# A change to a kernel

A Trainium2 kernel in raw Bass. Each change is traced through the code before it is run; then its result is given, and at the end why.

## The inputs

From the reference program:

~~~python
kernel_name = 'mk_decoder_postln_d2_seqx_r4_c2bcc1'
~~~

The reference program's inputs, by name, type and shape:

~~~text
x: float32 [2, 1024, 256]
ctx_768: float32 [2, 64, 192]
mask_1x1xSxS2_bk0: bool [1, 1, 1024, 64]
L0_attn_Wq: float32 [256, 256]
L0_attn_Wk: float32 [256, 256]
L0_attn_Wv: float32 [256, 256]
L0_attn_Wo: float32 [256, 256]
L0_attn_bo: float32 [256]
L0_xattn_W_d2v: float32 [256, 192]
L0_xattn_b_d2v: float32 [256]
L0_xattn_W_img: float32 [256, 256]
L0_xattn_b_img: float32 [256]
L0_xattn_W_txt: float32 [256, 256]
L0_xattn_b_txt: float32 [256]
L0_xattn_W_att0: float32 [128, 256]
L0_xattn_b_att0: float32 [128]
L0_xattn_W_att1: float32 [128, 256]
L0_xattn_b_att1: float32 [128]
L0_xattn_W_f1: float32 [1024, 512]
L0_xattn_b_f1: float32 [1024]
L0_xattn_W_f2: float32 [256, 1024]
L0_xattn_b_f2: float32 [256]
L0_ffn_router_W: float32 [256, 8]
L0_ffn_router_b: float32 [8]
L0_ffn_W1: float32 [8, 256, 1024]
L0_ffn_b1: float32 [8, 1024]
L0_ffn_W2: float32 [8, 1024, 256]
L0_ffn_b2: float32 [8, 256]
L1_attn_W_Q: float32 [256, 256]
L1_attn_W_K: float32 [256, 256]
L1_attn_W_V: float32 [256, 256]
L1_xattn_ln_gamma: float32 [256]
L1_xattn_ln_beta: float32 [256]
L1_xattn_Wq: float32 [256, 1024]
L1_xattn_Wkv: float32 [192, 2048]
L1_xattn_Wo: float32 [1024, 256]
L1_xattn_bo: float32 [256]
L1_ffn_w1_w: float32 [1024, 256]
L1_ffn_w1_s: float32 [1024]
L1_ffn_w2_w: float32 [1024, 256]
L1_ffn_w2_s: float32 [1024]
L1_ffn_h1_w: float32 [1024, 1024]
L1_ffn_h1_s: float32 [1024]
L1_ffn_h2_w: float32 [1024, 1024]
L1_ffn_h2_s: float32 [1024]
L1_ffn_w3_w: float32 [256, 1024]
L1_ffn_w3_s: float32 [256]
~~~

## The kernel

This version passes the check below. Parts that the changes do not touch are left out, as marked.

~~~python
from contextlib import ExitStack
# ... lines 2 to 7 stand in the diff
ALU = mybir.AluOpType
ACT = mybir.ActivationFunctionType
AX = mybir.AxisListType
RMAX = bass.bass_isa.ReduceOp.max
P = 128
B, S, D = 2, 1024, 256
N = B * S
NT = N // P
TB = S // P
KD = D // P
H, DH = 16, 16
SC, DC = 64, 192
FF = 1024
KF = FF // P
NE = 8
NS = 24
# ... lines 24 to 31 left out
class Chain:
    def __init__(self, nc, eng, sem):
        self.eng, self.sem, self.base, self.done = eng, sem, 0, 0
    def __call__(self, ins):
        self.behind(ins, 0)
    def behind(self, ins, later):
        ins.then_inc(self.sem, 1)
        self.done += 1
        self.eng.wait_ge(self.sem, self.base + self.done - later)
    def enter(self, i, per):
        self.before = self.base + self.done
        self.base, self.done, self.per = i * per + self.before, 0, per
    def leave(self, trips):
        assert self.done == self.per, f"the body has {self.done} links, not {self.per}"
        self.base, self.done = self.before + trips * self.per, 0
class Space:
    def __init__(self, nc, at, end):
        self.nc, self.at, self.end = nc, at, end
    def __call__(self, name, shape, dt):
        size = 1
        for n in shape[1:]:
            size *= n
        size *= mybir.dt.size(dt)
        t = self.nc.alloc_sbuf_tensor_at(name, shape, dt, offset=self.at)
        self.at += -(-size // 64) * 64
        assert self.at <= self.end, (name, self.at, self.end)
        return t
class Names:
    pass
def spread(ap, axis, n):
    ap = ap.unsqueeze(axis)
    shape = list(ap.shape)
    shape[axis] = n
    return ap.broadcast_to(shape)
def setup(nc, ctx, m, base):
    s = Space(nc, base, base + 212800)
    m.x = s("x_tok", [P, NT, D], F32)
    big = s.at
    m.big = big
    s.at += 131072
    m.w1e = Space(nc, big, big + 65536)("w1e", [P, NE, KD, FF], F32)
    m.w2e = Space(nc, big + 65536, big + 131072)("w2e", [P, NE, KF, D], F32)
# ... lines 74 to 82 stand in the diff
    m.s3 = s("s3", [P, D], F32)
    m.rb = s("rb", [P, NE], F32)
    m.rw = s("rw", [P, KD, NE], F32)
    m.gb = s("gb", [P, 2, KD], F32)
    m.sc1 = s("sc1", [P, 4, KF], F32)
# ... lines 88 to 94 stand in the diff
    m.hmax = s("hmax", [P, 2, KF, 2], F32)
    m.col = s("col", [P, 16], F32)
    m.bcol = s("bcol", [P, 16], F32)
    m.biasf = s("biasf", [P, 2, KF], F32)
    m.biasq = s("biasq", [P, 2, KF], F32)
    m.avg = s("avg", [P, KD, B], F32)
# ... lines 101 to 106 stand in the diff
    m.bf2 = s("bf2", [P, D], F32)
    m.kvT = s("kvT", [P, 2, B * SC], F32)
    m.kv = s("kv", [SC, 2, B, P], F32)
    m.zero = s("zero", [P, D], F32)
    m.work = s.at
# ... lines 112 to 123 left out
    m.xT = r("xT", [P, KD, N], F32)
    m.scr_b = r.at
def constants(nc, m, g, link):
    link(nc.gpsimd.memset(m.ident[:, :], 0.0))
    link(nc.gpsimd.affine_select(out=m.ident[:, :], in_=m.ident[:, :], compare_op=ALU.not_equal, fill=1.0,
                                 base=0, pattern=[[-1, P]], channel_multiplier=1))
    link(nc.gpsimd.tensor_copy(m.identb[:, :], m.ident[:, :]))
    nc.gpsimd.memset(m.ones[:, :], 1.0).then_inc(m.ones_ready, 1)
    link(nc.gpsimd.memset(m.onesb[:, :], 1.0))
    link(nc.gpsimd.affine_select(out=m.before[:, :], in_=m.onesb[:, :], compare_op=ALU.is_gt, fill=0.0,
                                 base=0, pattern=[[1, P]], channel_multiplier=-1))
# ... lines 135 to 137 left out
    link(nc.gpsimd.affine_select(out=m.tri[:, :, :], in_=m.tri[:, :, :], compare_op=ALU.is_ge, fill=0.0,
                                 base=0, pattern=[[1, H], [-1, H]], channel_multiplier=0))
    link(nc.gpsimd.memset(m.mhalf[:, :], -0.5))
    link(nc.gpsimd.memset(m.rep[:, :], 1.0))
def stage_bits(nc, m, ins):
    sem = m.sem
# ... lines 144 to 171 left out
    with nc.Block() as block:
# ... lines 173 to 188 left out
        def _(act):
# ... lines 190 to 194 left out
            act.dma_start(m.sc1[:, :, :], ins["sc1"]).then_inc(small_loaded, 16)
# ... lines 196 to 199 left out
        def _(g):
# ... lines 201 to 214 left out
            for n in range(3):
                g.wait_ge(col_ready, n + 1)
                nc.gpsimd.partition_all_reduce(m.col[:, 2 * n + 1:2 * n + 2], m.col[:, 2 * n:2 * n + 1],
                                               P, RMAX).then_inc(col_reduced, 1)
        @block.tensor
        def _(pe):
            pe.wait_ge(ones_ready := m.ones_ready, 1)
            pe.wait_ge(sums_ready, 1)
            nc.tensor.matmul(ps_sum[:, 0:8], m.ones[:, :], sums[:, :], start=True, stop=True).then_inc(sums_total, 1)
# ... lines 224 to 314 left out
def moments(nc, v, link, stats, src):
    link(nc.vector.bn_stats(stats[:, 0:6], src))
    v.sem_inc(link.sem, 1)
# ... lines 318 to 322 left out
    for lo in range(step, H, step):
# ... lines 324 to 328 left out
def stage_attn0(nc, m, ins):
    sem = m.sem
# ... lines 331 to 339 left out
    vs = [s(f"a_v{u}", [P, H, H], F32) for u in range(2)]
# ... lines 341 to 351 left out
    stats = [s(f"a_stats{u}", [P, 16], F32) for u in range(2)]
# ... lines 353 to 359 left out
    def first(t):
        return isinstance(t, int) and t == 0
    def last_step(t):
        return isinstance(t, int) and t == NT - 1
    with nc.Block() as block:
        @block.sync
        def _(sp):
            for u in range(2):
                sp.dma_start(xin[u][:, :, :], ins["xT"][u, :, :, :]).then_inc(xT_loaded[u], 16)
# ... lines 369 to 375 left out
        def _(g):
            def normed(t, u):
                g.wait_ge(var_ready, t + 1)
                power(nc, m, stats[u]).then_inc(pow_done, 1)
                g.wait_ge(x1_ready, t + 1)
                nc.gpsimd.tensor_tensor(m.x[:, bass.ds(t, 1), :], x1[u][:, :].unsqueeze(1),
                                        m.bf2[:, :].unsqueeze(1), ALU.add)
# ... lines 383 to 386 left out
        def _(pe):
# ... lines 388 to 394 left out
            def outputs(t, u):
                pe.wait_ge(attn_ready, t + 1)
                for k in range(KD):
                    last = nc.tensor.transpose(bank_t[u][:, k * P:(k + 1) * P],
                                               attn[:, :, :].rearrange("p a b -> p (a b)")[:, k * P:(k + 1) * P],
                                               m.ident[:, :])
                last.then_inc(attn_turned, 1)
                if not first(t):
                    pe.wait_ge(x1T_copied, t)
                pe.wait_ge(attnT_ready, t + 1)
                for k in range(KD):
                    last = nc.tensor.matmul(bank_o[u][:, 0:D], attnT[u][:, k, :], m.wo0[:, k, :],
                                            start=(k == 0), stop=(k == KD - 1))
                last.then_inc(out_done, 1)
# ... lines 409 to 429 left out
        def _(act):
            def prepared(t, u):
                act.wait_ge(qkv_done, t + 1)
                nc.scalar.activation(vs[u][:, :, :].rearrange("p a b -> p (a b)"), bank_v[u][:, 0:D],
                                     ACT.Copy).then_inc(v_copied, 1)
                act.wait_ge(pre_ready, t + 1)
                nc.scalar.activation(qk[u][:, :, :], qk[u][:, :, :], ACT.Exp).then_inc(exp_done, 1)
            def attn_copied(t, u):
                act.wait_ge(attn_turned, t + 1)
                nc.scalar.activation(attnT[u][:, :, :].rearrange("p k n -> p (k n)"), bank_t[u][:, 0:D],
                                     ACT.Copy).then_inc(attnT_ready, 1)
            def x1_copied(t, u):
                act.wait_ge(x1_turned, t + 1)
                nc.scalar.activation(m.xT[:, :, bass.ds(t * P, P)],
                                     bank_o[u][:, D:2 * D].rearrange("p (k n) -> p k n", k=KD),
                                     ACT.Copy).then_inc(x1T_copied, 1)
# ... lines 446 to 451 left out
            act.sem_inc(x1T_copied, 1)
# ... lines 453 to 456 left out
        def _(v):
# ... lines 458 to 468 left out
            def weights(t, u):
# ... lines 470 to 485 left out
                def part(lo, n):
# ... lines 487 to 490 left out
            def weighted(t, u):
                v.wait_ge(v_copied, t + 1)
                def part(lo, n):
# ... lines 494 to 500 left out
                v.sem_inc(attn_ready, 1)
            def summed(t, u):
                v.wait_ge(out_done, t + 1)
                link(V.tensor_tensor(r[:, :].unsqueeze(1), bank_o[u][:, 0:D].unsqueeze(1),
                                     m.x[:, bass.ds(t, 1), :], ALU.add))
                moments(nc, v, link, stats[u], r[:, :])
                V.tensor_scalar(stats[u][:, 8:9], stats[u][:, 7:8], LN_EPS, None, ALU.add).then_inc(var_ready, 1)
            def normalised(t, u):
                v.wait_ge(pow_done, t + 1)
                V.tensor_scalar(x1[u][:, :], r[:, :], stats[u][:, 6:7], stats[u][:, 9:10],
                                ALU.subtract, ALU.mult).then_inc(x1_ready, 1)
# ... lines 512 to 535 left out
def stage_mix(nc, m, ins):
    sem = m.sem
# ... lines 538 to 555 left out
    with nc.Block() as block:
        @block.gpsimd
        def _(g):
            g.wait_ge(amax_ready, 1)
            nc.gpsimd.partition_all_reduce(col[:, 1:2], col[:, 0:1], P, RMAX).then_inc(amax_reduced, 1)
# ... lines 561 to 594 left out
        def _(act):
            with act.Fori(0, JN) as j:
                for l in range(2):
                    for b in range(B):
                        act.wait_ge(sub_ready[b], j * 2 + l + 1)
                        nc.scalar.activation(pr[b][:, :, :], pr[b][:, :, :], ACT.Exp,
                                             scale=1.0 / 16.0).then_inc(exp_done[b], 1)
# ... lines 602 to 661 left out
def stage_bitffn(nc, m, ins):
    sem = m.sem
# ... lines 664 to 670 left out
    at = s("f_at", [P, KD, B], F32)
# ... lines 672 to 674 left out
    with nc.Block() as block:
        @block.gpsimd
        def _(g):
# ... lines 678 to 680 left out
            nc.gpsimd.partition_all_reduce(col[:, 5:6], col[:, 4:5], P, RMAX).then_inc(hmax_reduced, 1)
# ... lines 682 to 700 left out
        def _(v):
# ... lines 702 to 718 left out
            v.sem_inc(h_read, 4)
# ... lines 720 to 759 left out
    stats = [s(f"f_stats{u}", [P, 16], F32) for u in range(2)]
    NG = KF // 2
    def tile(j, b, u):
        return bass.ds(2 * j + b * TB + u, 1)
    with nc.Block() as block:
        @block.tensor
        def _(pe):
            def hidden(j, b, n):
                for f in range(KF):
                    if f % 2 == 0 and not (isinstance(n, int) and n == 0):
                        pe.wait_ge(g_read, (n - 1) * NG + f // 2 + 1)
                    for k in range(KD):
                        last = nc.tensor.matmul(m.banks[f // 2][:, f % 2 * BLK2:(f % 2 + 1) * BLK2],
                                                m.q["f1"][:, k, f * P:(f + 1) * P],
                                                m.qx[:, k, bass.ds(j * BLK2 + b * S, BLK2)],
                                                start=(k == 0), stop=(k == KD - 1))
                    if f % 2:
                        last.then_inc(g_done, 1)
            def turned(n):
                for u in range(2):
                    pe.wait_ge(x2_ready[u], n + 1)
                    for k in range(KD):
                        last = nc.tensor.transpose(m.banks[6 + u][:, k * P:(k + 1) * P],
                                                   x2[u][:, k * P:(k + 1) * P], m.ident[:, :])
                    last.then_inc(x2_turned[u], 1)
            def outputs(b, n):
                pe.wait_ge(qh_ready, n + 1)
                for u in range(2):
                    for k in range(KF):
                        last = nc.tensor.matmul(m.banks[4 + u][:, 0:D], qh[b][:, k, u * P:(u + 1) * P],
                                                m.q["f2"][:, k, :], start=(k == 0), stop=(k == KF - 1))
                    last.then_inc(o_done[u], 1)
# ... lines 792 to 818 left out
        def _(act):
            def hidden(b, n):
                for f in range(KF):
                    if f % 2 == 0:
                        act.wait_ge(g_done, n * NG + f // 2 + 1)
                    last = nc.scalar.activation(ht[b][:, f, :], m.banks[f // 2][:, f % 2 * BLK2:(f % 2 + 1) * BLK2],
                                                ACT.Relu, bias=m.biasq[:, b, f:f + 1], scale=m.rep[:, 0:1])
                    if f % 2:
                        last.then_inc(g_read, 1)
            def copied(n):
                for u in range(2):
                    act.wait_ge(x2_turned[u], n + 1)
                    nc.scalar.activation(x2T[u][:, :, :].rearrange("p k n -> p (k n)"), m.banks[6 + u][:, 0:D],
                                         ACT.Copy).then_inc(x2T_ready[u], 1)
# ... lines 833 to 843 left out
        def _(g):
            with g.Fori(0, J2) as j:
                for b in range(B):
                    for u in range(2):
                        g.wait_ge(var_ready[u], j * B + b + 1)
                        power(nc, m, stats[u]).then_inc(pow_done[u], 1)
# ... lines 850 to 853 left out
        def _(v):
# ... lines 855 to 862 left out
            def summed(j, b, n):
                for u in range(2):
                    v.wait_ge(o_done[u], n + 1)
                    link(nc.vector.scalar_tensor_tensor(r[u][:, :].unsqueeze(1), m.banks[4 + u][:, 0:D].unsqueeze(1),
                                                        m.rep[:, 1:2], m.x[:, tile(j, b, u), :], ALU.mult, ALU.add))
                    moments(nc, v, link, stats[u], r[u][:, :])
                    nc.vector.tensor_scalar(stats[u][:, 8:9], stats[u][:, 7:8], LN_EPS, None,
                                            ALU.add).then_inc(var_ready[u], 1)
            def logits(j, b, n):
# ... lines 872 to 875 left out
            def normalised(n):
                for u in range(2):
                    v.wait_ge(pow_done[u], n + 1)
                    nc.vector.tensor_scalar(x2[u][:, :], r[u][:, :], stats[u][:, 6:7], stats[u][:, 9:10],
                                            ALU.subtract, ALU.mult).then_inc(x2_ready[u], 1)
# ... lines 881 to 903 left out
def stage_route(nc, m, ins):
    sem = m.sem
# ... lines 906 to 925 left out
    with nc.Block() as block:
# ... lines 927 to 930 left out
        def _(g):
# ... lines 932 to 938 left out
            nc.gpsimd.tensor_copy(iota_s[:, :], iota_i[:, NE + NT:NE + NT + NS]).then_inc(iota_ready, 1)
# ... lines 940 to 955 left out
        def _(v):
# ... lines 957 to 960 left out
            V.tensor_tensor(d[:, :, :], m.logits[:, :, :], spread(t16[:, 0, :], 2, NE),
                            ALU.subtract).then_inc(diff_ready, 1)
# ... lines 963 to 993 left out
            V.tensor_copy(m.slot[:, :], t16[:, 3, :]).then_inc(slot_ready, 1)
def stage_experts(nc, m, ins):
    sem = m.sem
# ... lines 997 to 1022 left out
    with nc.Block() as block:
        @block.sync
        def _(sp):
            sp.wait_ge(m.scattered, 16 * NT)
            sp.sem_inc(xs_turned, 2)
            sp.sem_inc(y_ready, 2)
            def rows(n, u):
                sp.wait_ge(xs_turned, n + 1)
                sp.dma_start(xs[u][:, :], m.xs[bass.ds(n * P, P), :]).then_inc(xs_loaded[u], 16)
# ... lines 1032 to 1052 left out
        def _(g):
            g.sem_inc(y_free, 2)
            with g.Fori(0, TRIPS) as i:
                for u in range(2):
                    g.wait_ge(y_ready, 2 * i + u + 3)
                    g.dma_start(m.ys[bass.ds((2 * i + u) * P, P), :], y[u][:, :]).then_inc(y_stored[u], 16)
                for u in range(2):
                    g.wait_ge(y_stored[u], i * 16 + 16)
                    g.sem_inc(y_free, 1)
        @block.tensor
        def _(pe):
# ... lines 1064 to 1068 left out
            def hidden(n, u, e):
                pe.wait_ge(xsT_ready, n + 1)
                for c in range(2):
                    for k in range(KD):
                        last = nc.tensor.matmul(bank_h[u][c][:, :], xsT[u][:, k, :],
                                                m.w1e[:, bass.ds(e, 1), k, c * 512:(c + 1) * 512],
                                                start=(k == 0), stop=(k == KD - 1))
                last.then_inc(h_done, 1)
# ... lines 1077 to 1134 left out
        def _(v):
# ... lines 1136 to 1144 left out
            with v.Fori(0, TRIPS - 1) as i:
                for u in range(2):
                    rows_copied(2 * i + u + 1, 1 - u)
                    output(2 * i + u, u)
# ... lines 1149 to 1162 stand in the diff
    m.wqkv1 = s("wqkv1", [P, KD, 3 * D], F32)
# ... lines 1164 to 1182 stand in the diff
             "probT", "out_done", "out_var", "out_pow", "x5", "x5_turned", "x5_copied", "x5T_copied",
             "y_done", "y_read", "y_var", "y_pow", "y_ready", "y_stored", "y_free")
# ... lines 1185 to 1190 stand in the diff
    xn = x3
    stats = both("stats", [P, 16])
# ... lines 1193 to 1215 stand in the diff
    with nc.Block() as block:
# ... lines 1217 to 1227 stand in the diff
                    sp.dma_start(out[bass.ds(j * P + b * S, P), :], y[b][:, :]).then_inc(q["y_stored"][b], 16)
                for b in range(B):
                    sp.wait_ge(q["y_stored"][b], j * 16 + 16)
                    sp.sem_inc(q["y_free"][b], 1)
        @block.gpsimd
        def _(g):
            def powers(i, name, st):
# ... lines 1235 to 1272 stand in the diff
                pe.wait_ge(m.raws_loaded, 16 * 6)
                for n in range(2):
                    for f in range(KF):
                        c = f % 4 * P
                        for k, rows in ((0, P), (1, DC - P)):
                            last = nc.tensor.matmul(G[2 * n + f // 4][:, c:c + P],
                                                    wkv[0:rows, k, n * FF + f * P:n * FF + (f + 1) * P],
# ... lines 1280 to 1294 left out
            def folded_outputs():
                for b in range(B):
                    for c in range(4):
                        n = 4 + b * 4 + c
                        pe.wait_ge(fold_read, n - 1)
                        for h in range(4 * c, 4 * c + 4):
                            rows = slice(h % 2 * D2, (h % 2 + 1) * D2)
                            lo = h // 2 % 2 * D
# ... lines 1303 to 1307 left out
            def turned(a, src, name, done):
                for b in range(B):
                    pe.wait_ge(q[name][b], a + 1)
                    for k in range(KD):
                        last = nc.tensor.transpose(O[b][:, D + k * P:D + (k + 1) * P],
                                                   src[b][:, k * P:(k + 1) * P], m.ident[:, :])
                    last.then_inc(q[done][b], 1)
            def qkv(a, b):
                pe.wait_ge(q["x3T"][b], a + 1)
                for lo, hi, to in ((0, 2 * D, A[b][0]), (2 * D, 3 * D, A[b][1])):
                    for k in range(KD):
                        last = nc.tensor.matmul(to[:, 0:hi - lo], xT[b][:, k, :], m.wqkv1[:, k, lo:hi],
                                                start=(k == 0), stop=(k == KD - 1))
                last.then_inc(q["qkv_done"][b], 1)
            def scores(a, b):
                pe.wait_ge(q["xnT"][b], a + 1)
                for n in range(2):
                    nc.tensor.matmul(A[b][n][:, :], m.identb[:, :],
                                     m.maskb[:, bass.ds(a, 1), :].broadcast_to([P, 8, SC]),
                                     start=True, stop=False)
                    for k in range(KD):
                        last = nc.tensor.matmul(A[b][n][:, :], xT[b][:, k, :],
                                                m.M[:, b, k, n * 512:(n + 1) * 512],
                                                start=False, stop=(k == KD - 1))
                last.then_inc(q["score_done"][b], 1)
            def turned_probs(a, b):
                pe.wait_ge(q["prob"][b], a + 1)
                for k in range(KF):
                    last = nc.tensor.transpose(A[b][k // 4][:, k % 4 * P:(k % 4 + 1) * P],
                                               pr[b][:, k * P:(k + 1) * P], m.ident[:, :])
                last.then_inc(q["prob_turned"][b], 1)
            def summed(a, b):
                pe.wait_ge(q["probT"][b], a + 1)
                for k in range(KF):
# ... lines 1342 to 1380 stand in the diff
            for b in range(B):
                qkv(0, b)
            folded_queries()
            folded_outputs()
            turned(0, xn, "xn", "xn_turned")
            for b in range(B):
                scores(0, b)
            for b in range(B):
# ... lines 1389 to 1424 stand in the diff
                for b in range(B):
                    act.wait_ge(q["x3_turned"][b], a + 1)
                    nc.scalar.activation(xT[b][:, :, :].rearrange("p k n -> p (k n)"), O[b][:, D:2 * D],
                                         ACT.Copy).then_inc(q["x3T"][b], 1)
            def v_and_exp(a, b):
                act.wait_ge(q["qkv_done"][b], a + 1)
                nc.scalar.activation(vs[b][:, :, :].rearrange("p a b -> p (a b)"), A[b][1][:, 0:D],
                                     ACT.Copy).then_inc(q["v_copied"][b], 1)
                act.wait_ge(q["pre"][b], a + 1)
                nc.scalar.activation(qk[b], qk[b], ACT.Exp).then_inc(q["exp"][b], 1)
            def xn_copied(a):
                for b in range(B):
                    act.wait_ge(q["xn_turned"][b], a + 1)
# ... lines 1438 to 1445 left out
            def probs_copied(a, b):
# ... lines 1447 to 1449 left out
                for n in range(2):
                    last = nc.scalar.activation(pT[:, 4 * n:4 * n + 4, :].rearrange("p k n -> p (k n)"),
                                                A[b][n][:, :], ACT.Copy)
                last.then_inc(q["probT"][b], 1)
# ... lines 1454 to 1473 stand in the diff
                    for c in range(2):
                        last = nc.scalar.activation(t[:, 4 * c:4 * c + 4, :].rearrange("p f c -> p (f c)"),
                                                    G[2 * n + c][:, :], ACT.Copy)
# ... lines 1477 to 1505 left out
            for b in range(B):
                score_exp(0, b)
# ... lines 1508 to 1513 stand in the diff
                x3_copied(a)
                first(j, 5, 6)
                v_and_exp(a, 0)
                v_and_exp(a, 1)
                first(j, 6, KF)
                hidden(j, 0, 0, KF)
# ... lines 1520 to 1534 left out
        def _(v):
            link = m.vlink
            link.eng = v
            V = nc.vector
            def variance(stats, src, done):
                moments(nc, v, link, stats, src)
                V.tensor_scalar(stats[:, 8:9], stats[:, 7:8], LN_EPS, None, ALU.add).then_inc(done, 1)
# ... lines 1542 to 1557 stand in the diff
                    link(V.tensor_reduce(mx[b][:, 0, :], g32, AX.X, ALU.max))
                    V.tensor_tensor(qk[b].rearrange("p (g n) -> p g n", n=16), g32, spread(mx[b][:, 0, :], 2, 16),
                                    ALU.subtract).then_inc(q["pre"][b], 1)
                for b in range(B):
# ... lines 1562 to 1568 left out
                    def part(lo):
# ... lines 1570 to 1585 left out
                for b in range(B):
                    normed(b, a, xn[b][:, :], x4[b][:, :], "x4_pow").then_inc(q["xn"][b], 1)
# ... lines 1588 to 1604 left out
                for b in range(B):
                    v.wait_ge(q["out_done"][b], a + 1)
                    link(V.tensor_tensor(r[b][:, :], O[b][:, 0:D], x4[b][:, :], ALU.add))
                    variance(stats[b], r[b][:, :], q["out_var"][b])
# ... lines 1609 to 1619 stand in the diff
                                         ALU.add))
                    variance(ystats[b], y[b][:, :], q["y_var"][b])
                for b in range(B):
                    v.wait_ge(q["y_pow"][b], j + 1)
                    V.tensor_scalar(y[b][:, :], y[b][:, :], ystats[b][:, 6:7], ystats[b][:, 9:10], ALU.subtract,
                                    ALU.mult).then_inc(q["y_ready"][b], 1)
            for b in range(B):
# ... lines 1627 to 1641 stand in the diff
        m = Names()
        setup(nc, ctx, m, SBUF_BASE)
        m.xs = nc.dram_tensor("expert_rows", (NS * P, D), F32, kind="Internal").ap()
        m.ys = nc.dram_tensor("expert_out", (NS * P, D), F32, kind="Internal").ap()
        for stage in STAGES:
            own = []
            def sem(name):
                own.append(nc.alloc_semaphore(name))
                return own[-1]
# ... lines 1651 to 1654 left out
        m.sem = m.keep
# ... lines 1656 to 1716 left out
    ins = {name[3:]: nc.dram_tensor(name, a.shape, mybir.dt.from_np(a.dtype), kind="ExternalInput").ap()
           for name, a in arrays.items()}
# ... lines 1719 to 1722 left out
~~~

## The check

Each version is built for the chip and then run in the instruction-level simulator with its race detector on. The run must end, and the outputs must be finite and agree with the reference within bounds. A version can fail by a data race, a semaphore race, a deadlock, NaN or inf, wrong values, a read of memory that it has not written, or a refusal by the build. The simulator fills memory that was never written with NaN and refuses most reads of bytes that still belong to an earlier tile.

## Change 1, to the kernel above

~~~diff
--- before.py
+++ after.py
@@ -2,6 +2,7 @@
 import concourse.bass as bass
 from concourse import mybir
 F32 = mybir.dt.float32
+F32R = mybir.dt.float32r
 BF16 = mybir.dt.bfloat16
 U8 = mybir.dt.uint8
 U32 = mybir.dt.uint32
@@ -74,9 +75,6 @@
     m.scr = big + 131072 - 32768
     m.ident = s("ident", [P, P], F32)
     m.identb = s("identb", [P, P], BF16)
-    m.ones = s("ones", [P, P], F32)
-    m.onesb = s("onesb", [P, P], BF16)
-    m.before = s("before", [P, P], BF16)
     m.mhalf = s("mhalf", [P, 1], F32)
     m.maskb = s("maskb", [P, TB, SC], BF16)
     m.bo1 = s("bo1", [P, D], F32)
@@ -88,7 +86,6 @@
     m.slot = s("slot", [P, NT], U32)
     m.gate = s("gate", [P, NT], F32)
     m.te = s("te", [P, NS], U32)
-    m.logits = s("logits", [P, NT, NE], F32)
     m.wscale = s("wscale", [P, 8], F32)
     m.amax = s("amax", [P, NT], F32)
     m.amaxf = s("amaxf", [P, 8], F32)
@@ -101,6 +98,10 @@
     m.avgq = s("avgq", [P, KD, B], BF16)
     m.rep = s("rep", [P, 2], F32)
     m.late_work = s.at
+    m.ones = s("ones", [P, P], F32)
+    m.onesb = s("onesb", [P, P], BF16)
+    m.before = s("before", [P, P], BF16)
+    m.logits = s("logits", [P, NT, NE], F32)
     m.seg = s("seg", [P, H, H], F32)
     m.tri = s("tri", [P, H, H], F32)
     m.bo0 = s("bo0", [P, D], F32)
@@ -1149,14 +1150,18 @@
             rows_copied(NS - 1, 1)
             output(NS - 2, 0)
             output(NS - 1, 1)
+def two_names(s, name, shape):
+    at = s.at
+    whole = s(name, shape, F32)
+    return whole, s.nc.alloc_sbuf_tensor_at(name + "_reduced", shape, F32R, offset=at)
 def late_map(nc, m):
     s = Space(nc, m.big, m.big + 131072)
-    m.w1 = s("ffn_w1", [P, KD, FF], F32)
-    m.w2 = s("ffn_w2", [P, KD, FF], F32)
-    m.wh1 = s("ffn_h1", [P, KF, FF], F32)
+    m.w1 = two_names(s, "ffn_w1", [P, KD, FF])
+    m.w2 = two_names(s, "ffn_w2", [P, KD, FF])
+    m.wh1 = two_names(s, "ffn_h1", [P, KF, FF])
     m.late = s.at
-    m.wh2 = s("ffn_h2", [P, KF, FF], F32)
-    m.w3 = s("ffn_w3", [P, KF, D], F32)
+    m.wh2 = two_names(s, "ffn_h2", [P, KF, FF])
+    m.w3 = two_names(s, "ffn_w3", [P, KF, D])
     m.cross = s.at
     m.M = s("cross_M", [P, B, KD, FF], F32)
     m.Nv = s("cross_N", [P, B, KF, D], F32)
@@ -1164,19 +1169,21 @@
     m.y = [s(f"y{b}", [P, D], F32) for b in range(B)]
 def stage_layer1(nc, m, ins, out):
     sem = m.sem
+    PAIR = 2 * P
     late_map(nc, m)
-    m.attn1_loaded, m.ffn_loaded = sem("attn1_loaded"), sem("ffn_loaded")
+    m.attn1_loaded = sem("attn1_loaded")
     kv_done, kv_ready = sem("x_kv_done"), sem("x_kv_ready")
     fold_done, fold_read = sem("x_fold_done"), sem("x_fold_read")
     gathered, rest_gathered = sem("d_gathered"), sem("d_rest_gathered")
     wkv, wqT, wo, cx = m.raw_wkv, m.raw_wqT, m.raw_wo, m.raw_ctx
     late = Space(nc, m.late_work, m.end)
-    m.g = late("g_rows", [P, NT, D], F32)
+    g_rows = late("g_rows", [P, NT, D], F32)
+    lows = Space(nc, m.late_work, m.late_work + 16384)
+    hidden_lo = [two_names(lows, f"n_h{n}_lo", [P, KF, PAIR]) for n in "AB"]
     s = Space(nc, m.late, m.late + 32768)
     KT = s("x_KT", [P, KF, B * SC], F32)
     VT = s("x_VT", [P, KF, B * SC], F32)
     FOLDS = B * KD + B * 4
-    PAIR = 2 * P
     pair = lambda name: [sem(f"{name}{b}") for b in range(B)]
     names = ("var", "pow", "x3", "x3_turned", "x3T", "qkv_done", "v_copied", "pre", "exp", "attn_var", "attn_pow",
              "x4_var", "x4_pow", "xn", "xn_turned", "xnT", "score_done", "sub", "sexp", "prob", "prob_turned",
@@ -1185,6 +1192,7 @@
     q = {n: pair("d_" + n) for n in names}
     ab_done, ab_read, h0_ready = sem("n_ab_done"), sem("n_ab_read"), sem("n_h0_ready")
     h1_done, h1_ready, h2_done, h2_ready = sem("n_h1_done"), sem("n_h1_ready"), sem("n_h2_done"), sem("n_h2_ready")
+    h1_halves, h2_halves = sem("n_h1_halves"), sem("n_h2_halves")
     s = Space(nc, late.at, m.raw_at + 16384)
     both = lambda name, shape: [s(f"d_{name}{b}", shape, F32) for b in range(B)]
     r, x3, x4 = (both(n, [P, D]) for n in ("r", "x3", "x4"))
@@ -1193,23 +1201,29 @@
     ystats = both("ystats", [P, 16])
     mx = both("mx", [P, 2, 2 * H])
     xT = both("xT", [P, KD, P])
-    vs = both("v", [P, H, H])
+    vs = [t[:, :, :].rearrange("p k (e h) -> p (k e) h", h=H) for t in xT]
     pr = both("pr", [P, FF])
     qk = [t[:, 0:2 * D] for t in pr]
     pT = s("d_pT", [P, KF, P], F32)
     TWO = 2
     prod = [[pT[:, 0:4, :].rearrange("p k n -> p (k n)"), pT[:, 4:8, :].rearrange("p k n -> p (k n)"),
              pr[b][:, 2 * D:4 * D]] for b in range(B)]
-    T = s("d_T", [P, DH, DH], F32)
+    T = x4[0][:, :].rearrange("p (d e) -> p d e", d=DH)
+    x5T = [two_names(s, f"d_x5T_{n}", [P, KD, B, P]) for n in ("hi", "lo")]
+    low_bits = s("n_low_bits", [P, 8], F32)
+    general = s("n_general", [P, 1], U32)
     s = Space(nc, m.raw_at + 16384, m.end)
-    hA = s("n_hA", [P, KF, PAIR], F32)
-    hB = s("n_hB", [P, KF, PAIR], F32)
+    hA = [two_names(s, "n_hA_hi", [P, KF, PAIR]), hidden_lo[0]]
+    hB = [two_names(s, "n_hB_hi", [P, KF, PAIR]), hidden_lo[1]]
     A = [m.banks[3 * b:3 * b + 2] for b in range(B)]
     O = [m.banks[3 * b + 2] for b in range(B)]
     F = m.banks[6:8]
     G = [F[0], F[1], O[0], O[1]]
-    x5T = m.g[:, :, :].rearrange("p (b t) (k n) -> p k b t n", b=B, k=KD)
-    y, scaleof = m.y, m.sc1
+    y = m.y
+    split, bits_reduced, general_ready = sem("n_split"), sem("n_bits_reduced"), sem("n_general_ready")
+    bits_ready, weights_ready = sem("n_bits_ready"), sem("n_weights_ready")
+    w_loaded = [sem(f"w_loaded{n}") for n in range(5)]
+    x_summed = sem("d_x_summed")
     LAST = TB - 1
     def tile(i, b):
         return bass.ds(i + b * TB, 1)
@@ -1217,11 +1231,11 @@
         @block.sync
         def _(sp):
             sp.dma_start(m.wqkv1[:, :, :], ins["wqkv1"]).then_inc(m.attn1_loaded, 16)
-            for t, name in ((m.w1, "w1"), (m.w2, "w2"), (m.wh1, "h1")):
-                sp.dma_start(t[:, :, :], ins["F_" + name]).then_inc(m.ffn_loaded, 16)
+            for n, (t, name) in enumerate(((m.w1, "w1"), (m.w2, "w2"), (m.wh1, "h1"))):
+                sp.dma_start(t[0][:, :, :], ins["F_" + name]).then_inc(w_loaded[n], 16)
             sp.wait_ge(fold_done, FOLDS)
-            sp.dma_start(m.w3[:, :, :], ins["F_w3"]).then_inc(m.ffn_loaded, 16)
-            sp.dma_start(m.wh2[:, :, :], ins["F_h2"]).then_inc(m.ffn_loaded, 16)
+            sp.dma_start(m.w3[0][:, :, :], ins["F_w3"]).then_inc(w_loaded[3], 16)
+            sp.dma_start(m.wh2[0][:, :, :], ins["F_h2"]).then_inc(w_loaded[4], 16)
             with sp.Fori(0, TB) as j:
                 for b in range(B):
                     sp.wait_ge(q["y_ready"][b], j + 1)
@@ -1235,38 +1249,60 @@
                 for b in range(B):
                     g.wait_ge(q[name][b], i + 1)
                     power(nc, m, st[b]).then_inc(q[name.replace("var", "pow")][b], 1)
+            link = m.glink
+            link.eng = g
             def gates(j, lo, hi):
                 for f in range(lo, hi):
+                    whole, factor = hA[1][0][:, f, :], hB[1][0][:, f, :]
                     g.wait_ge(ab_read, j * KF + f + 1)
-                    nc.gpsimd.tensor_tensor(hA[:, f, :], hA[:, f, :], hB[:, f, :], ALU.mult).then_inc(h0_ready, 1)
-            def turn(a, j):
-                if j is not None:
-                    gates(j, 0, 2)
-                if a is not None:
-                    powers(a, "var", stats)
-                if j is not None:
-                    gates(j, 2, KF)
-                if a is not None:
-                    powers(a, "attn_var", stats)
-                    powers(a, "x4_var", stats)
-                    powers(a, "out_var", stats)
-                    for b in range(B):
-                        g.wait_ge(q["x5"][b], a + 1)
-                        nc.gpsimd.tensor_copy(m.x[:, tile(a, b), :], r[b][:, :].unsqueeze(1)) \
-                            .then_inc(q["x5_copied"][b], 1)
-                if j is not None:
-                    powers(j, "y_var", ystats)
+                    link(nc.gpsimd.tensor_tensor(whole, whole, factor, ALU.mult))
+                    link(nc.gpsimd.tensor_scalar(hA[0][1][:, f, :], whole, 1.0, None, ALU.mult))
+                    nc.gpsimd.tensor_tensor(hA[1][1][:, f, :], whole, hA[0][0][:, f, :],
+                                            ALU.subtract).then_inc(h0_ready, 1)
+            def lower_parts(j, n, lo, hi):
+                dst, halves, ready = ((hB, h1_halves, h1_ready), (hA, h2_halves, h2_ready))[n]
+                for f in range(lo, hi):
+                    g.wait_ge(halves, j * KF + f + 1)
+                    nc.gpsimd.tensor_tensor(dst[1][1][:, f, :], dst[1][0][:, f, :], dst[0][0][:, f, :],
+                                            ALU.subtract).then_inc(ready, 1)
+            def x5_copied(a):
+                for b in range(B):
+                    g.wait_ge(q["x5"][b], a + 1)
+                    nc.gpsimd.tensor_copy(m.x[:, tile(a, b), :], r[b][:, :].unsqueeze(1)) \
+                        .then_inc(q["x5_copied"][b], 1)
             for u in range(2):
                 g.wait_ge(m.y_stored[u], 16 * (NS // 2))
             for t in range(TB):
                 for b in range(B):
                     n = t + b * TB
-                    g.indirect_dma_start(m.g[:, n, :], None, m.ys, bass.IndirectOffsetOnAxis(m.slot[:, n:n + 1], 0)) \
+                    g.indirect_dma_start(g_rows[:, n, :], None, m.ys, bass.IndirectOffsetOnAxis(m.slot[:, n:n + 1], 0)) \
                         .then_inc(rest_gathered if t else gathered, 16)
-            turn(0, None)
-            with g.Fori(0, LAST) as i:
-                turn(i + 1, i)
-            turn(None, LAST)
+            powers(0, "var", stats)
+            powers(0, "attn_var", stats)
+            powers(0, "x4_var", stats)
+            powers(0, "out_var", stats)
+            x5_copied(0)
+            g.wait_ge(bits_ready, 1)
+            nc.gpsimd.partition_all_reduce(low_bits[:, 7:8], low_bits[:, 6:7], P, RMAX).then_inc(bits_reduced, 1)
+            with g.Fori(0, LAST) as j:
+                a = j + 1
+                link.enter(j, 2 * KF)
+                gates(j, 0, 4)
+                powers(a, "var", stats)
+                gates(j, 4, KF)
+                lower_parts(j, 0, 0, KF)
+                lower_parts(j, 1, 0, 1)
+                powers(a, "attn_var", stats)
+                powers(a, "x4_var", stats)
+                lower_parts(j, 1, 1, KF)
+                powers(a, "out_var", stats)
+                x5_copied(a)
+                powers(j, "y_var", ystats)
+            link.leave(LAST)
+            gates(LAST, 0, KF)
+            lower_parts(LAST, 0, 0, KF)
+            lower_parts(LAST, 1, 0, KF)
+            powers(LAST, "y_var", ystats)
         @block.tensor
         def _(pe):
             def keys_and_values():
@@ -1342,39 +1378,72 @@
                     last = nc.tensor.matmul(O[b][:, 0:D], pT[:, k, :], m.Nv[:, b, k, :],
                                             start=(k == 0), stop=(k == KF - 1))
                 last.then_inc(q["out_done"][b], 1)
-            def first(j, lo, hi):
+            def first(j, lo, hi, fast):
                 for f in range(lo, hi):
                     if f < 2:
-                        pe.wait_ge(q["x5T_copied"][f], j + 1)
+                        pe.wait_ge(split, j + 1)
                         pe.wait_ge(q["y_read"][f], j + 1)
-                        if f == 0:
-                            pe.wait_ge(q["x5T_copied"][1], j + 1)
                     else:
                         pe.wait_ge(ab_read, j * KF + f - 1)
                     for n, w in enumerate((m.w1, m.w2)):
-                        for k in range(KD):
-                            last = nc.tensor.matmul(F[f % 2][:, n * PAIR:(n + 1) * PAIR], w[:, k, f * P:(f + 1) * P],
-                                                    x5T[:, k, :, bass.ds(j, 1), :],
-                                                    start=(k == 0), stop=(k == KD - 1))
+                        for c in range(2 * KD):
+                            k, part = c // 2, c % 2
+                            last = nc.tensor.matmul(F[f % 2][:, n * PAIR:(n + 1) * PAIR],
+                                                    w[fast][:, k, f * P:(f + 1) * P],
+                                                    x5T[part][fast][:, k, :, :],
+                                                    start=(c == 0), stop=(c == 2 * KD - 1))
                     last.then_inc(ab_done, 1)
-            def hidden(j, n, lo, hi):
-                w, src, done, ready, before = ((m.wh1, hA, h1_done, h1_ready, h0_ready),
-                                               (m.wh2, hB, h2_done, h2_ready, h1_ready))[n]
+            def hidden(j, n, lo, hi, fast):
+                w, src, done, halves, before = ((m.wh1, hA, h1_done, h1_halves, h0_ready),
+                                                (m.wh2, hB, h2_done, h2_halves, h1_ready))[n]
                 for f in range(lo, hi):
                     if f == 0:
                         pe.wait_ge(before, j * KF + KF)
                     elif f >= 2:
-                        pe.wait_ge(ready, j * KF + f - 1)
-                    for k in range(KF):
-                        last = nc.tensor.matmul(F[f % 2][:, 0:PAIR], w[:, k, f * P:(f + 1) * P], src[:, k, :],
-                                                start=(k == 0), stop=(k == KF - 1))
+                        pe.wait_ge(halves, j * KF + f - 1)
+                    for c in range(2 * KF):
+                        k, part = c // 2, c % 2
+                        last = nc.tensor.matmul(F[f % 2][:, 0:PAIR], w[fast][:, k, f * P:(f + 1) * P],
+                                                src[part][fast][:, k, :],
+                                                start=(c == 0), stop=(c == 2 * KF - 1))
                     last.then_inc(done, 1)
-            def final(j, b):
+            def final(j, b, fast):
                 pe.wait_ge(h2_ready, j * KF + KF)
-                for k in range(KF):
-                    last = nc.tensor.matmul(F[b][:, 0:D], hA[:, k, b * P:(b + 1) * P], m.w3[:, k, :],
-                                            start=(k == 0), stop=(k == KF - 1))
+                for c in range(2 * KF):
+                    k, part = c // 2, c % 2
+                    last = nc.tensor.matmul(F[b][:, 0:D], hA[part][fast][:, k, b * P:(b + 1) * P],
+                                            m.w3[fast][:, k, :], start=(c == 0), stop=(c == 2 * KF - 1))
                 last.then_inc(q["y_done"][b], 1)
+            def turns(fast):
+                with pe.Fori(0, LAST) as j:
+                    a = j + 1
+                    first(j, 0, 5, fast)
+                    turned(a, x3, "x3", "x3_turned")
+                    first(j, 5, 6, fast)
+                    qkv(a, 0)
+                    qkv(a, 1)
+                    first(j, 6, KF, fast)
+                    hidden(j, 0, 0, KF, fast)
+                    hidden(j, 1, 0, 4, fast)
+                    turned(a, xn, "xn", "xn_turned")
+                    hidden(j, 1, 4, 5, fast)
+                    scores(a, 0)
+                    scores(a, 1)
+                    hidden(j, 1, 5, 6, fast)
+                    turned_probs(a, 0)
+                    hidden(j, 1, 6, 7, fast)
+                    summed(a, 0)
+                    turned_probs(a, 1)
+                    hidden(j, 1, 7, 8, fast)
+                    summed(a, 1)
+                    final(j, 0, fast)
+                    final(j, 1, fast)
+                    turned(a, r, "x5", "x5_turned")
+                first(LAST, 0, KF, fast)
+                hidden(LAST, 0, 0, KF, fast)
+                hidden(LAST, 1, 0, KF, fast)
+                final(LAST, 0, fast)
+                final(LAST, 1, fast)
             keys_and_values()
             turned(0, x3, "x3", "x3_turned")
             pe.wait_ge(m.attn1_loaded, 16)
@@ -1389,36 +1458,14 @@
                 turned_probs(0, b)
                 summed(0, b)
             turned(0, r, "x5", "x5_turned")
-            pe.wait_ge(m.ffn_loaded, 16 * 5)
-            with pe.Fori(0, LAST) as j:
-                a = j + 1
-                first(j, 0, 5)
-                turned(a, x3, "x3", "x3_turned")
-                first(j, 5, 6)
-                qkv(a, 0)
-                qkv(a, 1)
-                first(j, 6, KF)
-                hidden(j, 0, 0, KF)
-                hidden(j, 1, 0, 4)
-                turned(a, xn, "xn", "xn_turned")
-                hidden(j, 1, 4, 5)
-                scores(a, 0)
-                scores(a, 1)
-                hidden(j, 1, 5, 6)
-                turned_probs(a, 0)
-                hidden(j, 1, 6, 7)
-                summed(a, 0)
-                turned_probs(a, 1)
-                hidden(j, 1, 7, 8)
-                summed(a, 1)
-                final(j, 0)
-                final(j, 1)
-                turned(a, r, "x5", "x5_turned")
-            first(LAST, 0, KF)
-            hidden(LAST, 0, 0, KF)
-            hidden(LAST, 1, 0, KF)
-            final(LAST, 0)
-            final(LAST, 1)
+            for n in range(5):
+                pe.wait_ge(w_loaded[n], 16)
+            pe.wait_ge(weights_ready, 1)
+            wide = pe.value_load(general[0:1, 0:1], min_val=0, max_val=65535)
+            with pe.If(wide < 1):
+                turns(True)
+            with pe.Else():
+                turns(False)
         @block.scalar
         def _(act):
             def x3_copied(a):
@@ -1454,20 +1501,23 @@
             def x5_copied(a):
                 for b in range(B):
                     act.wait_ge(q["x5_turned"][b], a + 1)
-                    nc.scalar.activation(m.g[:, tile(a, b), :], O[b][:, D:2 * D].unsqueeze(1),
+                    nc.scalar.activation(x5T[0][1][:, :, b, :], O[b][:, D:2 * D].rearrange("p (k n) -> p k n", k=KD),
                                          ACT.Copy).then_inc(q["x5T_copied"][b], 1)
             def first(j, lo, hi):
                 for f in range(lo, hi):
                     act.wait_ge(ab_done, j * KF + f + 1)
-                    nc.scalar.activation(hA[:, f, :], F[f % 2][:, 0:PAIR], ACT.Silu, scale=m.sc1[:, 0, f:f + 1])
-                    nc.scalar.activation(hB[:, f, :], F[f % 2][:, PAIR:2 * PAIR], ACT.Copy,
+                    nc.scalar.activation(hA[1][0][:, f, :], F[f % 2][:, 0:PAIR], ACT.Silu,
+                                         scale=m.sc1[:, 0, f:f + 1])
+                    nc.scalar.activation(hB[1][0][:, f, :], F[f % 2][:, PAIR:2 * PAIR], ACT.Copy,
                                          scale=m.sc1[:, 1, f:f + 1]).then_inc(ab_read, 1)
             def hidden(j, n, lo, hi):
-                dst, done, ready = ((hB, h1_done, h1_ready), (hA, h2_done, h2_ready))[n]
+                dst, done, halves = ((hB, h1_done, h1_halves), (hA, h2_done, h2_halves))[n]
                 for f in range(lo, hi):
                     act.wait_ge(done, j * KF + f + 1)
-                    nc.scalar.activation(dst[:, f, :], F[f % 2][:, 0:PAIR], ACT.Gelu,
-                                         scale=m.sc1[:, 2 + n, f:f + 1]).then_inc(ready, 1)
+                    nc.scalar.activation(dst[0][1][:, f, :], F[f % 2][:, 0:PAIR], ACT.Gelu,
+                                         scale=m.sc1[:, 2 + n, f:f + 1])
+                    nc.scalar.activation(dst[1][0][:, f, :], F[f % 2][:, 0:PAIR], ACT.Gelu,
+                                         scale=m.sc1[:, 2 + n, f:f + 1]).then_inc(halves, 1)
             def keys_and_values():
                 for n, t in enumerate((KT, VT)):
                     act.wait_ge(kv_done, n + 1)
@@ -1508,6 +1558,14 @@
             for b in range(B):
                 probs_copied(0, b)
             x5_copied(0)
+            act.wait_ge(general_ready, 1)
+            wide = act.value_load(general[0:1, 0:1], min_val=0, max_val=65535)
+            with act.If(wide < 1):
+                for w in (m.w1, m.w2, m.wh1, m.wh2, m.w3):
+                    last = nc.scalar.activation(w[1][:, :, :], w[0][:, :, :], ACT.Copy)
+                last.then_inc(weights_ready, 1)
+            with act.Else():
+                act.sem_inc(weights_ready, 1)
             with act.Fori(0, LAST) as j:
                 a = j + 1
                 first(j, 0, 5)
@@ -1542,16 +1600,29 @@
             def normed(b, i, out, src, name):
                 v.wait_ge(q[name][b], i + 1)
                 return V.tensor_scalar(out, src, stats[b][:, 6:7], stats[b][:, 9:10], ALU.subtract, ALU.mult)
+            def experts_added(n):
+                return V.scalar_tensor_tensor(m.x[:, n:n + 1, :], g_rows[:, n:n + 1, :], m.gate[:, n:n + 1], m.x[:, n:n + 1, :],
+                                              ALU.mult, ALU.add)
+            def x5_split(a):
+                for b in range(B):
+                    v.wait_ge(q["x5T_copied"][b], a + 1)
+                    last = V.tensor_tensor(x5T[1][1][:, :, b, :], O[b][:, D:2 * D].rearrange("p (k n) -> p k n", k=KD),
+                                           x5T[0][0][:, :, b, :], ALU.subtract)
+                last.then_inc(split, 1)
+            def checked(n, w):
+                v.wait_ge(w_loaded[n], 16)
+                halves = w[0][:, :, :].rearrange("p k n -> p (k n)").bitcast(mybir.dt.uint16) \
+                    .rearrange("p (n t) -> p n t", t=2)
+                link(V.tensor_reduce(low_bits[:, n:n + 1], halves[:, :, 0], AX.X, ALU.max))
             def attention(a):
                 for b in range(B):
-                    if not isinstance(a, int):
+                    variance(stats[b], m.x[:, tile(a, b), :].rearrange("p a d -> p (a d)"), q["var"][b])
+                for b in range(B):
+                    normed(b, a, x3[b][:, :].unsqueeze(1), m.x[:, tile(a, b), :], "pow").then_inc(q["x3"][b], 1)
+                if not isinstance(a, int):
+                    for b in range(B):
                         v.wait_ge(q["x5_copied"][b], a)
                         v.wait_ge(q["x5_turned"][b], a)
-                    link(V.scalar_tensor_tensor(r[b][:, :].unsqueeze(1), m.g[:, tile(a, b), :],
-                                                m.gate[:, tile(a, b)], m.x[:, tile(a, b), :], ALU.mult, ALU.add))
-                    variance(stats[b], r[b][:, :], q["var"][b])
-                for b in range(B):
-                    normed(b, a, x3[b][:, :], r[b][:, :], "pow").then_inc(q["x3"][b], 1)
                 for b in range(B):
                     g32 = A[b][0][:, :].rearrange("p (g n) -> p g n", n=16)
                     v.wait_ge(q["qkv_done"][b], a + 1)
@@ -1609,11 +1680,13 @@
                 for b in range(B):
                     normed(b, a, r[b][:, :], r[b][:, :], "out_pow").then_inc(q["x5"][b], 1)
                     v.wait_ge(q["x5"][b], a + 1)
-            def outputs(j):
+            def outputs(j, a=None):
                 for b in range(B):
                     v.wait_ge(q["y_done"][b], j + 1)
                     v.wait_ge(q["y_free"][b], j + 1)
                     V.tensor_tensor(y[b][:, :], F[b][:, 0:D], m.s3[:, :], ALU.mult).then_inc(q["y_read"][b], 1)
+                if a is not None:
+                    x5_split(a)
                 for b in range(B):
                     v.wait_ge(q["y_read"][b], j + 2)
                     link(V.tensor_tensor(y[b][:, :].unsqueeze(1), y[b][:, :].unsqueeze(1), m.x[:, tile(j, b), :],
@@ -1627,15 +1700,28 @@
                 v.sem_inc(q["y_read"][b], 1)
                 v.sem_inc(q["y_free"][b], 1)
             v.wait_ge(gathered, 16 * B)
+            for b in range(B):
+                link(experts_added(b * TB))
             attention(0)
+            x5_split(0)
             v.wait_ge(rest_gathered, 16 * (NT - B))
+            for t in range(1, TB):
+                for b in range(B):
+                    n = t + b * TB
+                    link(experts_added(n))
+            for n, w in enumerate((m.w1, m.w2, m.wh1, m.w3, m.wh2)):
+                checked(n, w)
+            link(V.tensor_reduce(low_bits[:, 5:6], low_bits[:, 0:5], AX.X, ALU.max))
+            V.tensor_copy(low_bits[:, 6:7], low_bits[:, 5:6]).then_inc(bits_ready, 1)
+            v.wait_ge(bits_reduced, 1)
+            V.tensor_copy(general[:, :], low_bits[:, 7:8]).then_inc(general_ready, 1)
             with v.Fori(0, LAST) as i:
                 link.enter(i, ATTN1_LINKS + FFN1_LINKS)
                 attention(i + 1)
-                outputs(i)
+                outputs(i, i + 1)
             link.leave(LAST)
             outputs(LAST)
-ATTN1_LINKS = B * (4 + 1 + 3 + 32 + 4 + 4 + 1 + 2 + 2 + 4)
+ATTN1_LINKS = B * (3 + 1 + 3 + 32 + 4 + 4 + 1 + 2 + 2 + 4)
 FFN1_LINKS = B * 4
 def build(nc, ins, out):
     with ExitStack() as ctx:
~~~

### Trace

1. The hunks in order.
 - `F32R` is added. `ones`, `onesb`, `before` and `logits` move behind `late_work`.
 - `two_names` gives the five FFN weights an F32 and an F32R name each.
 - `m.g` becomes `g_rows`. `hidden_lo` covers the same 16384 bytes.
 - `vs` becomes a view of `xT`, and `T` a view of `x4[0]`. `x5T` hi/lo, `low_bits` and `general` are new. `hA` and `hB` become hi/lo pairs.
 - Semaphores: `w_loaded[5]`, `split`, `h1_halves`, `h2_halves`, `bits_ready`, `bits_reduced`, `general_ready`, `weights_ready`, `x_summed`.
 - GpSimd: `turn` is unrolled, with three-instruction gates and `lower_parts`.
 - PE: doubled contraction parts, and `turns(fast)` inside If/Else.
 - ScalarE: x5 copy to hi, two Gelu writes, conditional weight rounding.
 - VectorE: `experts_added` up front, `x5_split`, `checked`; the link count drops from 4 to 3.

2. Does `hidden_lo` overwrite live `g_rows`? `g_rows` is 16·256·4 = 16384 bytes; each low buffer is 8·256·4 = 8192, so both fill it exactly. The last reader is `link(experts_added(n))` on VectorE, which then runs `checked` and reaches `general_ready`. ScalarE waits `general_ready` before its first `first(0, ...)`. GpSimd's `gates` wait `ab_read`, which ScalarE raises later. This overlap is ordered.

3. Space in `Space(nc, late.at, m.raw_at + 16384)`. Removed: `vs` 2048 and `T` 1024. Added: `x5T` 2·2048, `low_bits` and `general` 64 each, 4224 in all, so +1152. The four tensors that moved behind `late_work` lower `late.at` by 512+256+256+512 = 1536. The definition of `raw_at` is left out; the printed growth is covered if it is unmoved. The moved tensors' printed uses lie in constants, the bits stage and routing, before the gathers.

4. `vs[b]` on `xT[b]`. `[P,2,128]` viewed as `p (k e) h` is `[P,16,16]`. ScalarE writes it after `qkv_done`, when PE has read `xT` for trip a. The next writer is `xn_copied`, waiting `xn_turned`, which follows VectorE's `xn`, after its attention reads of `vs`. `scores` reads `xT` afterwards, and trip a+1 rewrites it only after `x3_turned`, behind `scores` in PE order. The Trainium skill's TensorE page says matmuls start and complete in program order, so this closes.

5. `T` on `x4[0]`. The instructions that use `T` and write `x4` are left out (1570-1604). Printed readers of `x4` are on VectorE: `xn` and `O + x4`, both late in the trip. The printed lines show no conflict.

6. Moved waits in `attention`. Is `r` written before `x5_copied` and `x5_turned`? The new variance reads `m.x`, and `normed` writes `x3`; neither touches `r`. The waits still precede the remaining body. Does `m.x` tile a hold the sum? `experts_added` for tiles 0 and 8 is linked before `attention(0)`, and the other 14 are linked before the loop. GpSimd overwrites tile a only after `x5`, after its variance and `x3`. Closed.

7. x5 handover. `x5_copied(a)` fills hi from `O[b]` after `x5_turned`. `x5_split` waits `x5T_copied[b]` and subtracts hi from the same bank. ScalarE may read `O[1]` while VectorE reads `O[0]`: different banks, so no collision by the skill's PSUM page. `split` is 1 after tile 0; `first(0)` waits 1. In trip 3, `first(3)` waits 4, raised by `x5_split(3)` in `outputs(2, 3)`. `first(7)` waits 8, raised at i = 6. PE's next write to `O` follows `first(j, 0, 5)`, so VectorE's bank read is over. Rewriting `x5T` follows `x5_turned(a)`, behind all of `first(j)` on PE. The subtract has only one PSUM input.

8. Gates. ScalarE writes Silu to `hA[1][0]` and the factor to `hB[1][0]`, then raises `ab_read`. GpSimd links the product, links the rounded copy to `hA[0][1]`, then subtracts into `hA[1][1]`. Every read is behind its writer, and PE waits `h0_ready` ≥ 8j+8. The links per body are 2·8 = 16 = `2 * KF`, matching `link.enter`. The definition of `m.glink` is left out.

9. Hidden layers. Each f has two Gelus reading the bank; the second raises `halves`. PE at f waits `8j+f-1`, so the tile two earlier has been read twice and its bank is free. `lower_parts` waits `8j+f+1` and raises `ready`; the next layer waits 8j+8. Layer 0 writes `hB` only after `h1_done`, hence after all gates have read the factor. Layer 1 writes `hA` after `h2_done`, behind layer 0's PE reads. `final` waits `h2_ready`, and the next `first` follows it on PE before ScalarE rewrites `hA`. No stale read remains.

10. Could GpSimd's new order lock up? It does gates 0-3, then `var`. PE has `first` 0-4 free of `x3`, so `ab_read` reaches 4 and `pow` releases `x3`. VectorE produces `pre` with no further GpSimd work, so ScalarE reaches `first` 6-7 and the gates finish. `lower_parts(j,1,0,1)` needs one layer-1 half, and PE has four before `xn`. Next come `attn_var` and `x4_var`, which release `xn`. The remaining lower parts need h2 tiles 4-7, which are interleaved with `scores` and `turned_probs`; these need no power after `x4_var`. `out_var` follows `summed(a, 1)`, behind hidden 7. Then `final`, x5 turned, x5 copy, split, y variance. No cycle appears; ScalarE's middle order is left out.

11. Weight test. `checked` enumerates w1, w2, wh1, w3, wh2 and waits `w_loaded[0..4]`, matching SP's order. Columns 0-4, then 5, 6 and 7 of `low_bits` are written before they are read. The maximum is at most 65535, so fp32 and U32 hold it exactly. VectorE waits `bits_reduced`, then raises `general_ready` once. GpSimd waits `bits_ready` after `x5_copied(0)`, which VectorE's earlier `attention(0)` feeds; no cycle.

12. Branches. ScalarE's If and Else each add 1 to `weights_ready`; PE waits 1 and reads the same `general`, written earlier. In the fast branch all weights have zero low halves, so rounding is harmless, and the copies run under the F32R name. Every fast operand (`x5T`, `hA`, `hB`, weights) has an F32R writer: ScalarE, VectorE or GpSimd. The F32 branch reads the same bytes. The hi+lo sum preserves precision. Each output is ≤ 512 columns, with start only at c = 0 and stop at the last.

13. Counts. `ATTN1_LINKS` loses the linked add: 4 becomes 3. `x5_split` is unlinked; `outputs` still has 1+3 links per b. `outputs(LAST)` reads `m.x` after `y_done`, which depends on GpSimd work queued after the x5 copy; the skill calls that queue FIFO, but warns that the Q7 cores do not wait for each other. Here `h2_ready` needs all cores to complete later instructions, so each finished its earlier share.

14. `x_summed` is unused and harmless. Left-out lines (`glink`, `raw_at`, the semaphore total, users of `T`) are the remaining risk. The riskiest new access is VectorE's read of `O[b]` in `x5_split` against PE's next write, closed by `pe.wait_ge(split, j + 1)`. The forecast is a pass.

Verdict before the run: it passes the check (chance of passing: 78 in 100).

### Result

The version read memory that it had not written, or went out of bounds.

~~~text
RuntimeError: Attempt to read data for sbuf tensor d_x5T_hi_3522 (id: 187) accessed memory that's potentially conflicting with
  - d_x5T_hi_reduced_3523 (line 1156, 
~~~

## Trying a fix

The message, cut after its first conflict, refuses a read of `d_x5T_hi` because the bytes conflict with `d_x5T_hi_reduced`, the name allocated at line 1156. `two_names` makes two tensors on one address. ScalarE's `x5_copied` writes `x5T[0][1]`, the reduced name; after `x5T_copied`, VectorE's `x5_split` reads `x5T[0][0]`, the F32 name, which nothing wrote. The wait orders the bytes, but they belong to the other name. The same slip stands in `gates` (`hA[0][0]`), in `lower_parts` (`dst[0][0]`) and in PE's F32 branch, which reads `x5T`, `hA` and `hB` under index 0 after writers under index 1. A repair can read through the writer's name, bitcast to F32. Merging the names would also put F32 writers, such as the weight DMAs, on the F32R tensors, so the reads are mended.

~~~diff
--- before.py
+++ after.py
@@ -1258,5 +1258,5 @@
                     link(nc.gpsimd.tensor_tensor(whole, whole, factor, ALU.mult))
                     link(nc.gpsimd.tensor_scalar(hA[0][1][:, f, :], whole, 1.0, None, ALU.mult))
-                    nc.gpsimd.tensor_tensor(hA[1][1][:, f, :], whole, hA[0][0][:, f, :],
+                    nc.gpsimd.tensor_tensor(hA[1][1][:, f, :], whole, hA[0][1][:, f, :].bitcast(F32),
                                             ALU.subtract).then_inc(h0_ready, 1)
             def lower_parts(j, n, lo, hi):
@@ -1264,5 +1264,5 @@
                 for f in range(lo, hi):
                     g.wait_ge(halves, j * KF + f + 1)
-                    nc.gpsimd.tensor_tensor(dst[1][1][:, f, :], dst[1][0][:, f, :], dst[0][0][:, f, :],
+                    nc.gpsimd.tensor_tensor(dst[1][1][:, f, :], dst[1][0][:, f, :], dst[0][1][:, f, :].bitcast(F32),
                                             ALU.subtract).then_inc(ready, 1)
             def x5_copied(a):
@@ -1379,4 +1379,6 @@
                                             start=(k == 0), stop=(k == KF - 1))
                 last.then_inc(q["out_done"][b], 1)
+            def operand(ap, fast):
+                return ap if fast else ap.bitcast(F32)
             def first(j, lo, hi, fast):
                 for f in range(lo, hi):
@@ -1391,5 +1393,5 @@
                             last = nc.tensor.matmul(F[f % 2][:, n * PAIR:(n + 1) * PAIR],
                                                     w[fast][:, k, f * P:(f + 1) * P],
-                                                    x5T[part][fast][:, k, :, :],
+                                                    operand(x5T[part][1][:, k, :, :], fast),
                                                     start=(c == 0), stop=(c == 2 * KD - 1))
                     last.then_inc(ab_done, 1)
@@ -1405,5 +1407,5 @@
                         k, part = c // 2, c % 2
                         last = nc.tensor.matmul(F[f % 2][:, 0:PAIR], w[fast][:, k, f * P:(f + 1) * P],
-                                                src[part][fast][:, k, :],
+                                                operand(src[part][1][:, k, :], fast),
                                                 start=(c == 0), stop=(c == 2 * KF - 1))
                     last.then_inc(done, 1)
@@ -1412,5 +1414,5 @@
                 for c in range(2 * KF):
                     k, part = c // 2, c % 2
-                    last = nc.tensor.matmul(F[b][:, 0:D], hA[part][fast][:, k, b * P:(b + 1) * P],
+                    last = nc.tensor.matmul(F[b][:, 0:D], operand(hA[part][1][:, k, b * P:(b + 1) * P], fast),
                                             m.w3[fast][:, k, :], start=(c == 0), stop=(c == 2 * KF - 1))
                 last.then_inc(q["y_done"][b], 1)
@@ -1608,5 +1610,5 @@
                     v.wait_ge(q["x5T_copied"][b], a + 1)
                     last = V.tensor_tensor(x5T[1][1][:, :, b, :], O[b][:, D:2 * D].rearrange("p (k n) -> p k n", k=KD),
-                                           x5T[0][0][:, :, b, :], ALU.subtract)
+                                           x5T[0][1][:, :, b, :].bitcast(F32), ALU.subtract)
                 last.then_inc(split, 1)
             def checked(n, w):
~~~

Each split activation is now read under the name that wrote it: high parts and final low parts under index 1, the unrounded values under index 0. Weights keep index 0 for the F32 branch, where only the DMA writes them. Addresses, waits and link counts stay the same. The risks are an equal-size bitcast on a strided slice, a name check coarser than bytes while `hA[1]` alternates between names, and a fault in left-out lines that the first stop hid. Chance of passing: 77 in 100.

The patched version passed the check.

The run confirms that reading through the writer's name, bitcast to F32, passes the check; the patched version was not run on a chip. Addresses, instructions and waits are unchanged, so the patch quiets the ownership rule while the program moves the same bytes as before. It gives up no overlap and no part of the change. The hunks passed together; none was tested alone, and which PE branch ran is not shown.

## Why change 1 failed

The deciding rule comes from the check: most reads of bytes belonging to one tensor through an overlapping one are refused, even when a semaphore orders the read. Before the change `x5T` was a view of `m.g`, and `hA` and `hB` had one F32 name each, so writer and reader always shared a tensor.

On a chip both names are the same bytes, and the wait follows an increment on the producing instruction, which the PSUM page of the Trainium skill says fires at completion. Only the checker objects; the bitcast satisfies its ownership rule without changing the bytes read.

The trace in hindsight. Step 12 drew the wrong conclusion from a true sentence: "The F32 branch reads the same bytes." It took equal addresses as enough and never asked under which name they were written. The forecast of a pass in step 14 was therefore false. Step 7 met the failing pair itself, the hi copy and the subtract, but tested only order, banks, semaphore values and the number of PSUM inputs. Step 8 said "Every read is behind its writer", which holds for the order, without comparing names; step 9 passed the same split in `lower_parts`.

The printed code sufficed: `two_names` makes a second tensor with `alloc_sbuf_tensor_at`, and the check refuses most reads of bytes that still belong to an earlier tile. Step 14 picked the right instruction as riskiest but asked about its PSUM bank rather than its SBUF input, which is the operand that the patched version reads under its writer's name. The space sum of step 3 (+1152 against -1536) and the link count of step 8 recount correctly.

To carry over. When a change gives one SBUF range two tensor names, whether or not their dtypes differ, list for each read the name that last wrote those bytes. Most reads under the other name are refused by this simulator even when semaphores order them, while a `bitcast` of the written name passed here.
